# A change to a kernel

A Trainium2 kernel in raw Bass. Each change is traced through the code before it is run; then its result is given, and at the end why.

## The inputs

From the reference program:

~~~python
kernel_name = 'mk_xattn_ffn_d1_seqx_r4_0f6130'
~~~

The reference program's inputs, by name, type and shape:

~~~text
x: float32 [64, 128, 256]
ctx_768: float32 [64, 128, 192]
mask_BxS2_bk0: bool [64, 128]
L0_xattn_ln_x_g: float32 [192]
L0_xattn_ln_x_b: float32 [192]
L0_xattn_ln_l_g: float32 [256]
L0_xattn_ln_l_b: float32 [256]
L0_xattn_qn_g: float32 [64]
L0_xattn_kn_g: float32 [64]
L0_xattn_Wq: float32 [256, 256]
L0_xattn_Wkv: float32 [512, 192]
L0_xattn_Wlkv: float32 [512, 256]
L0_xattn_Wo: float32 [256, 256]
L0_xattn_bo: float32 [256]
L0_ffn_router_weight: float32 [32, 256]
L0_ffn_router_bias: float32 [32]
L0_ffn_gate_w: float32 [32, 128, 256]
L0_ffn_up_w: float32 [32, 128, 256]
L0_ffn_down_w: float32 [32, 256, 128]
L0_ffn_shared_gate_w: float32 [256, 256]
L0_ffn_shared_up_w: float32 [256, 256]
L0_ffn_shared_down_w: float32 [256, 256]
~~~

## The kernel

This version passes the check below. Parts that the changes do not touch are left out, as marked.

~~~python
import concourse.bass as bass
from concourse import mybir
from contextlib import ExitStack
P = 128
NB, D, DC = 64, 256, 192
H, DH = 4, 64
E, I, TOPK, NG = 32, 128, 4, 4
UNITS = NB // 2
T = NB * P
ROW = D + 2
TILES = (T * TOPK + E * (P - 1)) // P
SLOTS = 8
# ... lines 13 to 15 left out
KC = DC - P
LN_EPS, RMS_EPS = 1e-5, 1e-8
SCALE, ROUTE_SCALE = DH ** -0.5, 2.5
# ... lines 19 to 21 left out
class Unit:
    def __init__(self, i, par):
        self.i, self.par = i, par
        self.n = 2 * i + par
    def __add__(self, d):
        q, r = divmod(self.par + d, 2)
        return Unit(self.i + q, r)
    def exists(self):
        return 0 <= self.n < UNITS
def ge(eng, sem, value):
    if value > 0:
        eng.wait_ge(sem, value)
def upto(value, cap):
    return min(value, cap)
def at(start, n):
    return slice(start, start + n) if isinstance(start, int) else bass.ds(start, n)
def in_order(step, n):
    for s in range(n):
        step(Unit(s // 2, s % 2))
RSQRT_STEPS = 8
# ... lines 42 to 48 stand in the diff
IN_ARENA = 4
ER_DEPTH = 4
def build(nc, x, ctx, mask, ln_x_g, ln_x_b, ln_l_g, ln_l_b, qn_g, kn_g, wq, wkv, wlkv, wo, bo,
          rw, rb, gate, up, down, sgate, sup, sdown, out):
    fp32, bf16, i32, u8 = mybir.dt.float32, mybir.dt.bfloat16, mybir.dt.int32, mybir.dt.uint8
    ALU, ACT, AX = mybir.AluOpType, mybir.ActivationFunctionType, mybir.AxisListType.X
    lists = nc.dram_tensor("lists", [TILES * P, ROW], fp32).ap()
    expert_out = nc.dram_tensor("expert_out", [T * TOPK, D], fp32).ap()
    with ExitStack() as c:
        def sb(name, shape, dt=fp32):
            return c.enter_context(nc.sbuf_tensor(name, shape, dt))
        def pb(name, shape):
# ... lines 61 to 63 left out
        x1 = sb("x1", [P, NB, D])
        mr = sb("mr", [P, NB, 2])
        ident = sb("ident", [P, P])
        w_sg = sb("w_sg", [P, 2, 2 * P])
        w_su = sb("w_su", [P, 2, 2 * P])
        w_sd = sb("w_sd", [P, 2, D])
        arena = sb("arena", [P, E * 3 * D])
        used = [0]
        def part(*shape):
            n = 1
            for s in shape:
                n *= s
            v = arena[:, used[0]:used[0] + n]
            used[0] += n
            if len(shape) == 1:
                return v
            names = "abcd"[:len(shape)]
# ... lines 81 to 93 stand in the diff
        kT = part(4, 2, 2 * P)
        probs = part(2, H, 2 * P)
        probsT = part(2, 2, H * P)
        oT = part(D)
        vv = part(4 * 2, H, DH)
        spare = used[0]
        pay_mid = part(2, TOPK, ROW)
        late = 2 * E + 2 * 2 * P + 2 * TOPK * E + 2 * TOPK * ROW
        assert used[0] <= E * 3 * D - late, (used[0], E * 3 * D - late)
        used[0] = E * 3 * D - late
        w_r = part(2, E)
        n1T = part(2, 2 * P)
        wj = part(2, TOPK, E)
        pay_last = part(2, TOPK, ROW)
        early = E - -(-late // D)
        w_gu = arena[:, 0:E * 2 * D].rearrange("p (e k n) -> p e k n", e=E, k=2)
        w_dn = arena[:, E * 2 * D:E * 3 * D].rearrange("p (e n) -> p e n", e=E)
        pay = sb("pay", [P, 4, TOPK, ROW])
        mask_u8 = sb("mask_u8", [1, 4, 2, P], u8)
        mask_row = sb("mask_row", [1, 2, 2, 2, 2 * P], bf16)
        ones_row = sb("ones_row", [1, P], bf16)
# ... lines 115 to 121 stand in the diff
        stats = sb("stats", [P, 6, 6])
        mv = sb("mv", [P, 6, 2])
        va, ra, nb = sb("va", [P, 30]), sb("ra", [P, 30]), sb("nb", [P, 6])
        ry, rt = sb("ry", [P, 30]), sb("rt", [P, 30])
        nmax = sb("nmax", [P, 2, H])
        den, rden = sb("den", [P, 2, H]), sb("rden", [P, 2, H])
        esc = sb("esc", [P, 2, E])
        sc = sb("sc", [P, 2, E])
        sfc = sb("sfc", [P, 2, E])
        g8 = sb("g8", [P, 2, NG, 8])
        gs = sb("gs", [P, 2, 10])
        gr = sb("gr", [P, 2, 10])
# ... lines 134 to 141 left out
        before = sb("before", [P, 2, E], bf16)
# ... lines 143 to 152 left out
        history = sb("history", [P, UNITS, E])
# ... lines 154 to 164 left out
        hist_j = sb("hist_j", [P, UNITS * E], bf16)
# ... lines 166 to 168 left out
        ps = [pb(f"ps{n}", [P, 512]) for n in range(5)]
# ... lines 170 to 178 left out
        t_x, t_c, t_k, t_q, t_n = sem("t_x"), sem("t_c"), sem("t_k"), sem("t_q"), sem("t_n")
        e_x, e_c, e_k, e_q, e_n = sem("e_x"), sem("e_c"), sem("e_k"), sem("e_q"), sem("e_n")
        pa_full, pb_full, pc_full = sem("pa_full"), sem("pb_full"), sem("pc_full")
        pa_free, pb_free, pc_free = sem("pa_free"), sem("pb_free"), sem("pc_free")
        sq_full, ss_done, scaled = sem("sq_full"), sem("ss_done"), [sem("scaled0"), sem("scaled1")]
# ... lines 184 to 188 left out
        y_full, y_done = sem("y_full"), sem("y_done")
        pay_x, lg_full, lg_exp = sem("pay_x"), sem("lg_full"), sem("lg_exp")
# ... lines 191 to 198 left out
        ranks_read = sem("ranks_read")
# ... lines 200 to 205 left out
        rows = pay.rearrange("p a k n -> p (a k) n")
        xs = [rows[:, n, :] for n in range(SLOTS)]
        yy = [rows[:, SLOTS + n, 0:D] for n in range(SLOTS)]
# ... lines 209 to 228 left out
        def scaling(j):
            heads = raw[:, j, :].rearrange("p (g d) -> p g d", d=DH)
            return (heads, heads,
                    ra[:, 6 + 12 * j:18 + 12 * j].rearrange("p (g o) -> p g o", o=1).to_broadcast([P, 12, DH]))
        def paid(u):
            if u.n == UNITS - 1:
                return pay_last
            return pay_mid if u.n % 3 == 1 else pay[:, 0:2] if u.n % 3 == 0 else pay[:, 2:4]
        def slots(u):
            return slot[:, 3 if u.n == UNITS - 1 else u.n % 3]
# ... lines 239 to 253 left out
        def col(v, a, b):
            return v[a:b].rearrange("(p o) -> p o", o=1)
# ... lines 256 to 259 left out
        esum, e2 = part(2, D), part(2, 2, D)
        res = part(2, 2, D)
        late_set = [part(2 * D) for _ in range(4)]
# ... lines 263 to 274 left out
        @block.sync
        def _(sp):
            def load(u):
                ge(sp, hats, u.n - 1)
                ge(sp, mask_ready, u.n - 3)
                sp.dma_start(x1[:, at(2 * u.n, 2), :],
                             x[at(2 * u.n, 2)].rearrange("j p n -> p j n")).then_inc(loaded[u.par], 16)
                sp.dma_start(c_in[:, u.par], ctx[at(2 * u.n, 2)].rearrange("j p n -> p j n"))\
                  .then_inc(loaded[u.par], 16)
                sp.dma_start(mask_u8[0:1, u.n % 4], mask[0:1, at(2 * u.n, 2), :])\
                  .then_inc(loaded[u.par], 16)
            load(Unit(0, 0))
# ... lines 287 to 299 stand in the diff
            ):
                sp.dma_start(dst, src).then_inc(consts, 16)
            load(Unit(0, 1))
            for dst, src in ((w_sg, sgate), (w_su, sup), (w_sd, sdown)):
                sp.dma_start(dst[:, :, :], src.rearrange("(k p) n -> p k n", p=P)).then_inc(shared_in, 16)
            def blank_pages(at_page, n, signal):
                for m in range(0, n, FILL):
                    sp.dma_start(lists[at((at_page + m) * P, FILL * P), :].rearrange("(p k) n -> p k n", p=P),
                                 pad[:, :, :]).then_inc(signal, 16)
            def blank_unit(u):
                ge(sp, blank[u.par], BLANK_UNIT * u.i)
                blank_pages(2 * TOPK * u.n + E, 2 * TOPK, blank[u.par])
# ... lines 312 to 317 left out
            def step(s):
                if (s + 3).exists():
                    load(s + 3)
                if s.exists():
                    blank_unit(s)
                if (s + -2).exists() and s.exists():
# ... lines 324 to 327 left out
            in_order(step, UNITS + 2)
            sp.wait_ge(y_done, NB)
# ... lines 330 to 334 left out
            for b in range(3):
                sp.wait_ge(scat[b], scattered(b, UNITS))
            for par in range(2):
                sp.wait_ge(blank[par], BLANK_UNIT * UNITS // 2)
            sp.wait_ge(rows_ready, UNITS)
# ... lines 340 to 360 left out
            for v in range(UNITS):
                if v + ER_DEPTH < UNITS:
                    load_er(v + ER_DEPTH)
                store(v)
            for m in stored:
                sp.wait_ge(m, 16 * UNITS // 2)
        @block.gpsimd
        def _(pool):
            pool.memset(ident[:, :], 0.0).then_inc(q3, 1)
# ... lines 370 to 388 left out
            pool.affine_select(out=ident[:, :], in_=ident[:, :], compare_op=ALU.not_equal, fill=1.0,
# ... lines 390 to 410 left out
            def scatter(u):
                ge(pool, placed, u.n + 1)
                if (u + 2).exists():
                    pool.wait_ge(spread[u.par], 32 * (u.i + 1))
                ge(pool, rows_ready, u.n + 1)
                if u.n == 0:
                    pool.wait_ge(blank_start, 16 * E // FILL)
                ge(pool, blank[u.par], BLANK_UNIT * (u.i + 1))
                paced = (u + 4).exists()
                for j in range(2):
                    for k in range(TOPK):
                        if paced and (j, k) == (0, 2):
                            pool.wait_ge(pb_full, 2 * u.n + 10)
                        if paced and (j, k) == (0, 3):
                            pool.wait_ge(s_full, 2 * u.n + 8)
# ... lines 426 to 436 stand in the diff
            def step(s):
                a, r = s + 1, s + -3
                if a.exists():
                    add_bias(a)
                    mask_bias(a)
                if r.exists():
                    places(r)
                    scatter(r)
            mask_bias(Unit(0, 0))
            pool.wait_ge(consts, 16 * CONSTS)
            add_bias(Unit(0, 0))
            in_order(step, UNITS + 3)
# ... lines 449 to 455 left out
                scatter_tile(t, t % SLOTS)
        @block.tensor
        def _(pe):
            pe.wait_ge(consts, 16 * CONSTS)
            pe.wait_ge(made, MADE)
            def turn_inputs(u):
                pe.wait_ge(xhat, u.n + 1)
                ge(pe, e_k, 2 * u.n)
                for j in range(2):
                    for k in range(2):
                        m = pe.transpose(ps[0][:, k * D + j * P:k * D + (j + 1) * P],
                                         x_hat[:, j, k * P:(k + 1) * P], ident[:, :])
# ... lines 468 to 485 stand in the diff
                b = 2 * u.n + j
                pe.wait_ge(e_x, u.n + 1)
                tok = slice(j * P, (j + 1) * P)
                if j == 0:
# ... lines 490 to 507 stand in the diff
                tok = slice(j * P, (j + 1) * P)
# ... lines 509 to 515 stand in the diff
            def turn_k(u, j):
# ... lines 517 to 526 stand in the diff
                m.then_inc(t_k, 1)
            def turn_q(u):
                pe.wait_ge(e_k, 2 * u.n + 1)
                for k in range(2):
                    for j in range(2):
                        m = pe.transpose(ps[1][:, k * D + j * P:k * D + (j + 1) * P],
                                         raw[:, j, k * P:(k + 1) * P], ident[:, :])
                m.then_inc(t_q, 1)
            def scores(u, j):
                b = 2 * u.n + j
                pe.wait_ge(mask_ready, u.n + 1)
                pe.wait_ge(e_q, u.n + 1)
                pe.wait_ge(e_k, b + 1)
# ... lines 540 to 542 left out
                for ch in range(2):
                    for r in range(2):
                        rows = slice(r * DH, (r + 1) * DH)
                        m = pe.matmul(psS[:, r, ch], qT[rows, u.par, ch, j, :],
                                      kT[rows, 2 * u.par + j, ch, :], start=False, stop=ch == 1)
                m.then_inc(s_full, 1)
            def turn_probs(u, j):
                b = 2 * u.n + j
                pe.wait_ge(exp_done, b + 1)
                for key in range(2):
                    for g in range(H):
                        m = pe.transpose(psS[:, key].rearrange("p a n -> p (a n)")[:, g * P:(g + 1) * P],
                                         probs[:, j, g, key * P:(key + 1) * P], ident[:, :])
                m.then_inc(pt_full, 1)
            def mix_values(u, j):
                b = 2 * u.n + j
                pe.wait_ge(pt_ev, b + 1)
                pe.wait_ge(pc_free, b + 1)
                ge(pe, ot_ev, b)
                for ch in range(2):
                    for key in range(2):
                        for r in range(2):
                            g, h = 2 * r + ch, 2 * ch + r
                            m = pe.matmul(psO[r * DH:(r + 1) * DH, ch * P:(ch + 1) * P],
                                          vv[:, 4 * u.par + 2 * j + key, h, :], probsT[:, j, key, g * P:(g + 1) * P],
                                          start=key == 0, stop=key == 1)
                m.then_inc(pv_full, 1)
            def out_proj(u, j):
# ... lines 571 to 586 stand in the diff
                pe.wait_ge(ch_done, u.n + 1)
                pe.wait_ge(lg_exp, upto(u.n + 1, UNITS))
                pe.wait_ge(pc_free, upto(2 * u.n + 8, NB))
                pe.wait_ge(before_done, u.n + 1)
                for j in range(2):
                    o = ps[4][:, D + (2 + j) * E:D + (3 + j) * E]
                    pe.matmul(o, tri[:, :], chosen[:, u.par, j, :], start=True, stop=False)
                    if j == 1:
                        pe.matmul(o, ones_sq[:, :], chosen[:, u.par, 0, :], start=False, stop=False)
                    pe.matmul(o, ones_sq[:, :], before[:, u.par, :], start=False, stop=True)
                pe.matmul(ps[4][:, D + 4 * E:D + 5 * E], ones_sq[:, :], before[:, 1 - u.par, :],
                          start=True, stop=True).then_inc(pos_full, 1)
            def step(s):
                a, cc, r = s + 1, s + -2, s + -3
                scores(s, 0)
                if r.exists():
# ... lines 603 to 619 stand in the diff
                if a.exists():
                    turn_k(a, 0)
                turn_probs(s, 1)
# ... lines 623 to 638 stand in the diff
            turn_inputs(Unit(0, 1))
            in_order(step, UNITS)
            dbank = [psS[:, 0].rearrange("p a n -> p (a n)"), psS[:, 1].rearrange("p a n -> p (a n)")]
            def shared_turn(u):
                pe.wait_ge(nh, u + 1)
                ge(pe, nt_ev, u)
                for j in range(2):
                    for k in range(2):
                        m = pe.transpose(psO[:, k * D + j * P:k * D + (j + 1) * P],
                                         n1_of(u)[:, j, k * P:(k + 1) * P], ident[:, :])
                m.then_inc(nt_full, 1)
            def shared_up(u, mm):
                pe.wait_ge(nt_ev, u + 1)
                if u == 0:
                    pe.wait_ge(y_done, NB - 1 + mm)
# ... lines 654 to 667 left out
            def table_as_row():
                pe.wait_ge(table_made, 1)
                for q in range(NPT):
                    m = pe.matmul(ps[4][0:1, q * P:(q + 1) * P], tab_f[:, q:q + 1], ident[:, :], start=True, stop=True)
                m.then_inc(table_row, 1)
            last = Unit(UNITS // 2 - 1, 1)
# ... lines 674 to 699 left out
            pe.wait_ge(rows_ready, UNITS)
# ... lines 701 to 704 left out
            def turn_x(t, n):
                pe.wait_ge(xs_in[n], arrived(t))
                ge(pe, xst_ev, t - 1)
                for k in range(2):
                    m = pe.transpose(ps[n % 2][:, k * P:(k + 1) * P], xs[n][:, k * P:(k + 1) * P], ident[:, :])
# ... lines 710 to 746 left out
            for u in range(EARLY, UNITS + 1):
                if u < UNITS:
                    shared_up(u, 0)
                if u + 1 < UNITS:
                    shared_turn(u + 1)
                if u < UNITS:
# ... lines 753 to 756 left out
        def _(act):
            act.wait_ge(made, MADE)
            def normalise_x(u):
                act.wait_ge(dN, N_LINKS * (u.n + 1))
                ge(act, t_x, u.n)
                for j in range(2):
                    a = act.activation(x_hat[:, j, :], x1[:, at(2 * u.n + j, 1), :].rearrange("p a n -> p (a n)"),
                                       ACT.Identity, bias=nb[:, j:j + 1], scale=ra[:, j:j + 1])
                a.then_inc(xhat, 1)
            def normalise_c(u):
                ge(act, t_c, u.n)
                for j in range(2):
                    a = act.activation(c_hat[:, j, :], c_in[:, u.par, j, :],
                                       ACT.Identity, bias=nb[:, 2 + j:3 + j], scale=ra[:, 2 + j:3 + j])
                a.then_inc(hats, 1)
            def rows_to_scatter(u, j):
                if j == 0:
                    act.wait_ge(dN, N_LINKS * (u.n + 5))
                    if u.n != UNITS - 1:
                        ge(act, scat[u.n % 3], scattered(u.n % 3, u.n))
                many = 1 if (u + 2).exists() else TOPK
                act.activation(paid(u)[:, j, 0:many, 0:D], x1[:, at(2 * u.n + j, 1), :].to_broadcast([P, many, D]),
                               ACT.Identity, bias=nb[:, 4 + j:5 + j], scale=ra[:, 4 + j:5 + j]).then_inc(pay_x, 1)
            def inputs(u):
                act.wait_ge(t_x, u.n + 1)
                ge(act, pc_full, 2 * u.n)
                for k in range(2):
                    a = act.activation(lnT[:, k, :], ps[0][:, k * D:(k + 1) * D], ACT.Identity,
# ... lines 785 to 808 stand in the diff
                act.activation(vv[:, 4 * u.par + 2 * j + 1, :, 0:DH],
                               ps[4][:, 0:D].rearrange("p (h d) -> p h d", d=DH), ACT.Copy).then_inc(pc_free, 1)
            def exps(u, j):
                b = 2 * u.n + j
                act.wait_ge(m_done, b + 1)
                ge(act, pt_full, b - 1)
                for g in range(H):
                    a = act.activation(probs[:, j, g, :], psS[:, g // 2, g % 2], ACT.Exp,
                                       bias=nmax[:, j, g:g + 1], accum_out=den[:, j, g:g + 1])
                a.then_inc(den_done, 1)
            def weigh_probs(u, j):
                b = 2 * u.n + j
                act.wait_ge(rden_done, b + 1)
                for g in range(H):
                    a = act.activation(probs[:, j, g, :], probs[:, j, g, :], ACT.Copy, scale=rden[:, j, g:g + 1])
                a.then_inc(exp_done, 1)
            def probs_copy(u, j):
                b = 2 * u.n + j
                act.wait_ge(pt_full, b + 1)
                ge(act, pv_full, b - 1)
                for key in range(2):
                    a = act.activation(probsT[:, j, key, :], psS[:, key].rearrange("p a n -> p (a n)"), ACT.Copy)
                a.then_inc(pt_ev, 1)
            def o_copy(u, j):
                b = 2 * u.n + j
                act.wait_ge(pv_full, b + 1)
                ge(act, y_full, b)
                act.activation(oT, psO[:, 0:D], ACT.Copy).then_inc(ot_ev, 1)
# ... lines 837 to 847 stand in the diff
                ge(act, s_full, 2 * (u.n - 2) + j + 1)
                act.activation(kT[:, 2 * u.par + j].rearrange("p k n -> p (k n)"), ps[1 - j][:, :], ACT.Copy)\
                   .then_inc(e_k, 1)
            def q_copy(u):
                act.wait_ge(t_q, u.n + 1)
                act.activation(qT[:, u.par].rearrange("p k j n -> p (k j n)"), ps[1][:, :], ACT.Copy,
                               scale=gqk[:, 0:1]).then_inc(e_q, 1)
            def step(s):
                a, cc = s + 1, s + -2
                if cc.exists():
                    rows_to_scatter(cc, 0)
                    rows_to_scatter(cc, 1)
                exps(s, 0)
                if a.exists():
                    projected_q(a, 0)
# ... lines 863 to 877 stand in the diff
                o_copy(s, 0)
# ... lines 879 to 884 stand in the diff
                if a.exists():
                    k_copy(a, 1)
                    q_copy(a)
                    values_copy(a, 1)
                else:
                    rows_to_scatter(s + -1, 0)
                    rows_to_scatter(s + -1, 1)
                o_copy(s, 1)
                if (s + 2).exists():
                    inputs(s + 2)
            normalise_x(Unit(0, 0))
# ... lines 896 to 905 stand in the diff
            k_copy(Unit(0, 0), 1)
            act.wait_ge(gains, 2)
            q_copy(Unit(0, 0))
            inputs(Unit(0, 1))
            in_order(step, UNITS)
            def norm_again(u):
                ge(act, nt_full, u)
                for j in range(2):
                    b = 2 * u + j
                    a = act.activation(n1_of(u)[:, j, :], x1[:, b, :], ACT.Identity,
                                       bias=mr[:, b, 0:1], scale=mr[:, b, 1:2])
                a.then_inc(nh, 1)
            def turned(u):
                act.wait_ge(nt_full, u + 1)
                ge(act, sgu_full, 2 * u)
                act.activation(shared_set(u)[1], psO[:, :], ACT.Copy).then_inc(nt_ev, 1)
# ... lines 922 to 925 left out
            last = Unit(UNITS // 2 - 1, 1)
            act.wait_ge(scat[1], scattered(1, UNITS - 1))
            norm_again(0)
            turned(0)
            for u in range(EARLY):
                if u + 1 < EARLY:
                    if u + 1 == IN_ARENA:
                        act.wait_ge(scat[2], scattered(2, UNITS))
# ... lines 934 to 936 left out
                if u == 1:
                    act.wait_ge(blank_start, 16 * E // FILL)
                    for par in range(2):
                        act.wait_ge(blank[par], BLANK_UNIT * UNITS // 2)
# ... lines 941 to 955 left out
            def rows_copy(t, n):
                act.wait_ge(xst_full, t + 1)
                ge(act, gu_full, t - 1)
                act.activation(xsT[:, n % 2, :], ps[n % 2][:, 0:D], ACT.Copy).then_inc(xst_ev, 1)
            def weights_copy(t, n, e):
                ge(act, gu_full, t - 1)
                act.activation(w_now[n % 2], w_gu[:, at(e, 1)].rearrange("p a k n -> p (a k) n"), ACT.Copy)\
# ... lines 963 to 988 left out
            for u in range(EARLY, UNITS):
                if u + 1 < UNITS:
                    norm_again(u + 1)
                shared_silu(u, 0)
                if u + 1 < UNITS:
# ... lines 994 to 996 left out
        def _(dve):
# ... lines 998 to 1005 left out
            def parts_of(run):
                return run.exists(), (run + -4).exists()
            def input_statistics(run):
                ge(dve, loaded[run.par], 48 * (run.i + 1))
                for j in range(2):
                    dve.bn_stats(stats[:, j, :], x1[:, at(2 * run.n + j, 1), :].rearrange("p a n -> p (a n)"))
                    m = dve.bn_stats(stats[:, 2 + j, :], c_in[:, run.par, j, :])
                m.then_inc(dI, 1)
            def x1_statistics(run):
                link, n = chain(dN, N_LINKS, run)
                new, old = parts_of(run)
                if old:
                    u = run + -4
                    ge(dve, y_done, 2 * u.n + 2)
# ... lines 1020 to 1022 left out
                else:
                    link(dve.bn_stats(stats[:, 4, :], c_in[:, run.par, 0, :]))
                if new:
                    ge(dve, dI, run.n + 1)
# ... lines 1027 to 1029 left out
            def square_sums(u, j):
                b = 2 * u.n + j
                dve.wait_ge(sq_full, b + 1)
                dve.tensor_reduce(va[:, 6 + 12 * j:18 + 12 * j],
                                  sq[:, j, :].rearrange("p (g d) -> p g d", d=DH), AX, ALU.add).then_inc(ss_done, 1)
            def norms(run):
                link, n = chain(dN, N_LINKS, run)
                n[0] = 2
                new, old = parts_of(run)
                heads = run + -2
# ... lines 1040 to 1044 left out
                if heads.exists():
                    dve.wait_ge(ss_done, 2 * heads.n + 2)
                    v = va[:, 6:30]
                    m = dve.tensor_scalar(v, v, 1.0 / DH, RMS_EPS * RMS_EPS, ALU.mult, ALU.max)
                link(m)
                lo = 0 if new else 4
                top = 30 if heads.exists() else hi
                ge(dve, hats, upto(run.n, UNITS))
                ge(dve, pay_x, 2 * (run.n - 4))
                rsqrt(link, ra[:, lo:top], va[:, lo:top], ry[:, lo:top], rt[:, lo:top])
                if old:
                    u = run + -4
                    dve.scalar_tensor_tensor(mr[:, at(2 * u.n, 2), 0], mv[:, 4:6, 0], -1.0, ra[:, 4:6], ALU.mult, ALU.mult)
                    dve.tensor_copy(mr[:, at(2 * u.n, 2), 1:2], ra[:, 4:6].rearrange("p (j o) -> p j o", o=1))
                link(dve.scalar_tensor_tensor(nb[:, lo:hi], mv[:, lo:hi, 0], -1.0, ra[:, lo:hi], ALU.mult, ALU.mult))
# ... lines 1060 to 1065 stand in the diff
                dve.wait_ge(s_full, b + 1)
                ge(dve, exp_done, b - 1)
                dve.tensor_reduce(nmax[:, j, :], psS[:, :, :, :].rearrange("p r k n -> p (r k) n"), AX, ALU.max,
                                  negate=True).then_inc(m_done, 1)
            def invert_sums(u, j):
                b = 2 * u.n + j
                dve.wait_ge(den_done, b + 1)
                dve.reciprocal(rden[:, j, :], den[:, j, :]).then_inc(rden_done, 1)
            def residual(u, j):
                b = 2 * u.n + j
                dve.wait_ge(y_full, b + 1)
                dve.wait_ge(biased, u.n + 1)
                xb = x1[:, at(b, 1), :].rearrange("p a n -> p (a n)")
                dve.tensor_tensor(xb, xb, ps[2 + j][:, 0:D], ALU.add).then_inc(y_done, 1)
            def top_scores(u):
                link, n = chain(dR, R_LINKS, u)
                dve.wait_ge(lg_exp, u.n + 1)
                link(dve.tensor_scalar(esc[:, :, :], esc[:, :, :], 1.0, None, ALU.add))
                link(dve.reciprocal(sc[:, :, :], esc[:, :, :]))
# ... lines 1085 to 1126 left out
            def read_ranks(u):
# ... lines 1128 to 1132 left out
                dve.tensor_scalar(need_i[:, :], ps[4][:, D + 4 * E:D + 5 * E], float(P - 1), None, ALU.add)\
                   .then_inc(ranks_read, 1)
            def assign(u):
# ... lines 1136 to 1138 left out
                dve.wait_ge(ranks_read, u.n + 1)
# ... lines 1140 to 1160 left out
                n[0] = A_LINKS
                link(dve.tensor_tensor(code2[:, :, :], code[:, :, :], chosen[:, u.par], ALU.mult))
                for j in range(2):
                    m = dve.max(c8[:, j, :], code2[:, j, :])
                link(m)
                for j in range(2):
                    for k in range(TOPK):
                        m = dve.scalar_tensor_tensor(wj[:, j, k, :], code2[:, j, :], c8[:, j, k:k + 1], wts[:, j, :],
                                                     ALU.is_equal, ALU.mult, accum_out=paid(u)[:, j, k, D:D + 1])
                link(m)
                dve.tensor_scalar(slots(u), c8[:, :, 0:TOPK], -1.0, None, ALU.add).then_inc(rows_ready, 1)
                assert n[0] == R_LINKS, n[0]
# ... lines 1173 to 1178 stand in the diff
                    assign(r)
# ... lines 1180 to 1187 stand in the diff
                    square_sums(a, 0)
                    square_sums(a, 1)
                maxima(s, 1)
                if any(parts_of(run)) or a.exists():
                    norms(run)
                invert_sums(s, 1)
                if a.exists():
                    scale_heads(a, 0)
                    scale_heads(a, 1)
                if cc.exists():
                    top_scores(cc)
                residual(s, 0)
                if cc.exists():
# ... lines 1201 to 1204 left out
            input_statistics(Unit(0, 0))
            x1_statistics(Unit(0, 0))
            norms(Unit(0, 0))
            dve.wait_ge(consts, 16 * CONSTS)
# ... lines 1209 to 1212 left out
            input_statistics(Unit(0, 1))
            x1_statistics(Unit(0, 1))
            norms(Unit(0, 1))
            input_statistics(Unit(1, 0))
# ... lines 1217 to 1222 left out
            in_order(step, UNITS)
# ... lines 1224 to 1238 left out
            last = Unit(UNITS // 2 - 1, 1)
# ... lines 1240 to 1313 left out
            for u in range(EARLY, UNITS + 1):
                if u < UNITS:
# ... lines 1316 to 1319 left out
                while summed < min(u, (u - EARLY + 1) * UNITS // (UNITS - EARLY + 1)):
                    sum_rows(summed)
                    summed += 1
            assert summed == UNITS
def kernel(x, ctx_768, mask_BxS2_bk0, L0_xattn_ln_x_g, L0_xattn_ln_x_b, L0_xattn_ln_l_g, L0_xattn_ln_l_b,
# ... lines 1325 to 1332 left out
    arrays = dict(
        x=x, ctx=ctx_768, mask=np.asarray(mask_BxS2_bk0).reshape(1, NB, P),
        ln_x_g=L0_xattn_ln_x_g, ln_x_b=L0_xattn_ln_x_b, ln_l_g=L0_xattn_ln_l_g, ln_l_b=L0_xattn_ln_l_b,
        qn_g=L0_xattn_qn_g, kn_g=L0_xattn_kn_g,
        wq=np.asarray(L0_xattn_Wq).T, wkv=np.asarray(L0_xattn_Wkv).T, wlkv=np.asarray(L0_xattn_Wlkv).T,
# ... lines 1338 to 1347 left out
    out = nc.dram_tensor("out_0", (NB, P, D), mybir.dt.float32, kind="ExternalOutput").ap()
# ... lines 1349 to 1352 left out
~~~

## The check

Each version is built for the chip and then run in the instruction-level simulator with its race detector on. The run must end, and the outputs must be finite and agree with the reference within bounds. A version can fail by a data race, a semaphore race, a deadlock, NaN or inf, wrong values, a read of memory that it has not written, or a refusal by the build. The simulator fills memory that was never written with NaN and refuses most reads of bytes that still belong to an earlier tile. The race detector takes semaphore waits and drains, with what follows from them, as order. Queue order serves between TensorE's matmuls and transposes, except in the row-tile case below; on another engine it does not order a compute instruction's write after an earlier compute instruction's read, whatever the distance. It also counts as data races, when nothing orders them, two engines on one PSUM bank and 32-partition quadrant, reads included; two matmuls from different row tiles of one tiling mode into one bank and quadrant; and two Pool instructions in which different Q7 cores both read or both write the same 16 partitions, the cores being counted from each operand's start partition. A wait on an engine's compute instruction covers its earlier compute instructions. Most reads of SBUF or PSUM bytes last written under another tensor's name are refused, padding included.

## Change 1, to the kernel above

~~~diff
--- before.py
+++ after.py
@@ -42,7 +42,7 @@
 N_LINKS = 4 + RSQRT_STEPS
 G_LINKS, C_LINKS, A_LINKS, R_LINKS = 8, 13, 20, 23
 BLANK_UNIT = 16 * 2 * TOPK // FILL
-CONSTS = 20
+CONSTS = 26
 MADE = 16
 DESTS = 16
 EARLY = 7
@@ -81,13 +81,13 @@
             return v.rearrange(f"p ({' '.join(names)}) -> p {' '.join(names)}",
                                **dict(zip(names, shape)))
         w_lat = part(2, 3 * D)
-        w_ctx = part(2, 2 * D)
+        w_ctx = part(3, 2 * D)
         w_o = part(2, D)
         c_in = part(2, 2, DC)
         x_hat = part(2, D)
         c_hat = part(2, DC)
         lnT = part(2, 2 * P)
-        cT = part(2, 2 * P)
+        cT = part(3, P)
         sq = part(2, 3 * D)
         raw = part(2, 3 * D)
         qT = part(2, 2, 2, P)
@@ -115,7 +115,7 @@
         ones_sq = sb("ones_sq", [P, P], bf16)
         tri = sb("tri", [P, P], bf16)
         gl, bl = sb("gl", [P, 2]), sb("bl", [P, 2])
-        gx, bx = sb("gx", [P, 2]), sb("bx", [P, 2])
+        gx, bx = sb("gx", [P, 3]), sb("bx", [P, 3])
         gqk = sb("gqk", [P, 3])
         bo_b = sb("bo_b", [P, D])
         rb_b = sb("rb_b", [P, 1, E])
@@ -287,13 +287,16 @@
             for dst, src in (
                 (w_lat[:, :, 0:D], wq.rearrange("(k p) n -> p k n", p=P)),
                 (w_lat[:, :, D:3 * D], wlkv.rearrange("(k p) n -> p k n", p=P)),
-                (w_ctx[:, 0, :], wkv[0:P, :]), (w_ctx[0:KC, 1, :], wkv[P:DC, :]),
+                (w_ctx[:, 0, :], wkv[0:P, :]), (w_ctx[:, 1, :], wkv[KC:DC, :]),
+                (w_ctx[0:KC, 2, :], wkv[P:DC, :]), (w_ctx[KC:P, 2, :], wkv[0:KC, :]),
                 (w_o, wo.rearrange("(k p) n -> p k n", p=P)),
                 (w_r, rw.rearrange("(k p) n -> p k n", p=P)),
                 (gl[:, 0:1], col(ln_l_g, 0, P)), (gl[:, 1:2], col(ln_l_g, P, D)),
                 (bl[:, 0:1], col(ln_l_b, 0, P)), (bl[:, 1:2], col(ln_l_b, P, D)),
-                (gx[:, 0:1], col(ln_x_g, 0, P)), (gx[0:KC, 1:2], col(ln_x_g, P, DC)),
-                (bx[:, 0:1], col(ln_x_b, 0, P)), (bx[0:KC, 1:2], col(ln_x_b, P, DC)),
+                (gx[:, 0:1], col(ln_x_g, 0, P)), (gx[:, 1:2], col(ln_x_g, KC, DC)),
+                (gx[0:KC, 2:3], col(ln_x_g, P, DC)), (gx[KC:P, 2:3], col(ln_x_g, 0, KC)),
+                (bx[:, 0:1], col(ln_x_b, 0, P)), (bx[:, 1:2], col(ln_x_b, KC, DC)),
+                (bx[0:KC, 2:3], col(ln_x_b, P, DC)), (bx[KC:P, 2:3], col(ln_x_b, 0, KC)),
                 (gqk[0:DH, 1:2], col(qn_g, 0, DH)), (gqk[DH:P, 1:2], col(qn_g, 0, DH)),
                 (gqk[0:DH, 2:3], col(kn_g, 0, DH)), (gqk[DH:P, 2:3], col(kn_g, 0, DH)),
                 (bo_b[:, :], wide(bo)), (rb_b[:, 0, :], wide(rb)),
@@ -426,11 +429,11 @@
                         if paced and (j, k) == (1, 0):
                             pool.wait_ge(pv_full, 2 * u.n + 7)
                         if paced and (j, k) == (1, 1):
+                            pool.wait_ge(y_full, 2 * u.n + 7)
+                        if paced and (j, k) == (1, 2):
                             pool.wait_ge(pt_full, 2 * u.n + 8)
-                        if paced and (j, k) == (1, 2):
+                        if paced and (j, k) == (1, 3):
                             pool.wait_ge(pv_full, 2 * u.n + 8)
-                        if paced and (j, k) == (1, 3):
-                            pool.wait_ge(y_full, 2 * u.n + 7)
                         pool.indirect_dma_start(
                             lists, bass.IndirectOffsetOnAxis(ap=slots(u)[:, j, k:k + 1], axis=0),
                             paid(u)[:, j, k, :], None).then_inc(scat[u.n % 3], 16)
@@ -468,18 +471,20 @@
                 m.then_inc(t_x, 1)
                 pe.wait_ge(hats, u.n + 1)
                 ge(pe, e_q, u.n)
-                for j in range(2):
-                    pe.transpose(ps[1][:, j * P:(j + 1) * P], c_hat[:, j, 0:P], ident[:, :])
-                    m = pe.transpose(ps[1][0:KC, D + j * P:D + (j + 1) * P], c_hat[:, j, P:DC], ident[:, :])
+                hat = c_hat.rearrange("p j n -> p (j n)")
+                for q in range(3):
+                    m = pe.transpose(ps[1][:, q * P:(q + 1) * P], hat[:, q * P:(q + 1) * P], ident[:, :])
                 m.then_inc(t_c, 1)
             def turn_n1(u):
                 pe.wait_ge(pay_x, 2 * u.n + 2)
-                pe.wait_ge(e_x, upto(u.n + 4, UNITS))
-                pe.wait_ge(e_k, upto(2 * u.n + 6, NB))
+                pe.wait_ge(y_done, upto(2 * u.n + 3, NB))
+                pe.wait_ge(pa_free, upto(2 * u.n + 7, NB))
+                pe.wait_ge(e_k, upto(2 * u.n + 4, NB))
                 ge(pe, e_n, u.n)
+                bank = ps[2] if (u + 2).exists() else ps[0]
                 for j in range(2):
                     for k in range(2):
-                        m = pe.transpose(ps[0][:, k * D + j * P:k * D + (j + 1) * P],
+                        m = pe.transpose(bank[:, k * D + j * P:k * D + (j + 1) * P],
                                          paid(u)[:, j, 0, k * P:(k + 1) * P], ident[:, :])
                 m.then_inc(t_n, 1)
             def project_q(u, j):
@@ -490,18 +495,18 @@
                     ge(pe, y_done, 2 * u.n - 3)
                 ge(pe, pa_free, b)
                 for k in range(2):
-                    m = pe.matmul(ps[2][:, :], lnT[:, k, tok], w_lat[:, k, 0:2 * D], start=k == 0, stop=k == 1)
+                    m = pe.matmul(ps[2 - 2 * j][:, :], lnT[:, k, tok], w_lat[:, k, 0:2 * D], start=k == 0, stop=k == 1)
                 m.then_inc(pa_full, 1)
-            def project_kv(u, j):
-                b = 2 * u.n + j
+            def project_kv(u):
                 pe.wait_ge(e_c, u.n + 1)
-                tok = slice(j * P, (j + 1) * P)
-                if j == 0:
-                    ge(pe, y_done, 2 * (u.n - 1))
-                ge(pe, pb_free, b)
-                pe.matmul(ps[3][:, :], cT[:, 0, tok], w_ctx[:, 0, :], start=True, stop=False)
-                pe.matmul(ps[3][:, :], cT[0:KC, 1, tok], w_ctx[0:KC, 1, :], start=False, stop=True)\
-                  .then_inc(pb_full, 1)
+                ge(pe, y_done, 2 * (u.n - 1))
+                ge(pe, pb_free, 2 * u.n)
+                for j in range(2):
+                    pe.matmul(ps[3 - 2 * j][:, :], cT[:, 2 * j, :], w_ctx[:, j, :], start=True, stop=False)
+                for j in range(2):
+                    rows = slice(j * KC, (j + 1) * KC)
+                    m = pe.matmul(ps[3 - 2 * j][:, :], cT[rows, 1, :], w_ctx[rows, 2, :], start=False, stop=True)
+                m.then_inc(pb_full, 2)
             def project_v(u, j):
                 b = 2 * u.n + j
                 pe.wait_ge(e_x, u.n + 1)
@@ -509,7 +514,6 @@
                 ge(pe, pc_free, b)
                 if j == 0:
                     ge(pe, ranks_read, u.n - 3)
-                ge(pe, lg_exp, u.n - 3 + j)
                 for k in range(2):
                     m = pe.matmul(ps[4][:, 0:D], lnT[:, k, tok], w_lat[:, k, 2 * D:3 * D], start=k == 0, stop=k == 1)
                 m.then_inc(pc_full, 1)
@@ -517,10 +521,9 @@
                 bank = ps[1 - j]
                 pe.wait_ge(scaled[j], u.n + 1)
                 if j == 0:
-                    pe.wait_ge(e_c, u.n + 1)
+                    pe.wait_ge(pb_free, 2 * u.n + 2)
                 else:
-                    pe.wait_ge(e_x, u.n + 1)
-                    ge(pe, e_n, u.n - 2)
+                    pe.wait_ge(pa_free, 2 * u.n + 2)
                 for k in range(2):
                     pe.transpose(bank[:, k * D:k * D + P], raw[:, j, 2 * D + k * P:2 * D + (k + 1) * P], ident[:, :])
                     m = pe.transpose(bank[:, k * D + P:(k + 1) * D], raw[:, j, D + k * P:D + (k + 1) * P], ident[:, :])
@@ -571,16 +574,27 @@
                 b = 2 * u.n + j
                 pe.wait_ge(ot_ev, b + 1)
                 pe.wait_ge(pb_free, upto(2 * u.n + 4, NB))
+                if j == 0:
+                    pe.wait_ge(pa_free, upto(2 * u.n + 3, NB))
+                    ge(pe, e_n, u.n - 1)
+                else:
+                    ge(pe, lg_exp, u.n - 1)
                 for k in range(2):
                     m = pe.matmul(ps[2 + j][:, 0:D], oT[:, k * P:(k + 1) * P], w_o[:, k, :], start=k == 0, stop=k == 1)
                 m.then_inc(y_full, 1)
+            def logits_at(u):
+                return ps[3][:, 0:2 * E] if (u + 2).exists() else ps[4][:, D:D + 2 * E]
             def logits(u):
                 pe.wait_ge(e_n, u.n + 1)
-                ge(pe, ranks_read, u.n)
-                pe.wait_ge(pc_free, upto(2 * u.n + 7, NB))
+                if (u + 2).exists():
+                    pe.wait_ge(y_done, 2 * u.n + 4)
+                    pe.wait_ge(pb_free, upto(2 * u.n + 7, NB))
+                else:
+                    ge(pe, ranks_read, u.n)
+                    pe.wait_ge(pc_free, NB)
                 for j in range(2):
                     for k in range(2):
-                        m = pe.matmul(ps[4][:, D + j * E:D + (j + 1) * E], n1T[:, k, j * P:(j + 1) * P], w_r[:, k, :],
+                        m = pe.matmul(logits_at(u)[:, j * E:(j + 1) * E], n1T[:, k, j * P:(j + 1) * P], w_r[:, k, :],
                                       start=k == 0, stop=k == 1)
                 m.then_inc(lg_full, 1)
             def positions(u):
@@ -603,17 +617,17 @@
                     positions(r)
                 if a.exists():
                     project_q(a, 0)
-                    project_kv(a, 0)
+                    project_kv(a)
                     project_q(a, 1)
                 turn_probs(s, 0)
                 if cc.exists():
                     turn_n1(cc)
                 if a.exists():
-                    project_kv(a, 1)
+                    project_v(a, 0)
                 scores(s, 1)
+                mix_values(s, 0)
                 if a.exists():
-                    project_v(a, 0)
-                mix_values(s, 0)
+                    project_v(a, 1)
                 if cc.exists():
                     logits(cc)
                 out_proj(s, 0)
@@ -623,16 +637,16 @@
                 if a.exists():
                     turn_k(a, 1)
                     turn_q(a)
-                    project_v(a, 1)
                 mix_values(s, 1)
                 if (s + 2).exists():
                     turn_inputs(s + 2)
                 out_proj(s, 1)
             turn_inputs(Unit(0, 0))
-            for j in range(2):
-                project_q(Unit(0, 0), j)
-                project_kv(Unit(0, 0), j)
-                project_v(Unit(0, 0), j)
+            project_q(Unit(0, 0), 0)
+            project_kv(Unit(0, 0))
+            project_q(Unit(0, 0), 1)
+            project_v(Unit(0, 0), 0)
+            project_v(Unit(0, 0), 1)
             turn_k(Unit(0, 0), 0)
             turn_k(Unit(0, 0), 1)
             turn_q(Unit(0, 0))
@@ -785,24 +799,33 @@
                                        bias=bl[:, k:k + 1], scale=gl[:, k:k + 1])
                 a.then_inc(e_x, 1)
                 act.wait_ge(t_c, u.n + 1)
-                act.activation(cT[:, 0, :], ps[1][:, 0:D], ACT.Identity, bias=bx[:, 0:1], scale=gx[:, 0:1])
-                act.activation(cT[0:KC, 1, :], ps[1][0:KC, D:2 * D], ACT.Identity,
-                               bias=bx[0:KC, 1:2], scale=gx[0:KC, 1:2]).then_inc(e_c, 1)
+                for q, g in ((0, 0), (1, 2), (2, 1)):
+                    a = act.activation(cT[:, q, :], ps[1][:, q * P:(q + 1) * P], ACT.Identity,
+                                       bias=bx[:, g:g + 1], scale=gx[:, g:g + 1])
+                a.then_inc(e_c, 1)
             def projected_q(u, j):
                 b = 2 * u.n + j
                 act.wait_ge(pa_full, b + 1)
                 ge(act, ss_done, b - 1)
-                act.activation(sq[:, j, 0:2 * D], ps[2][:, :], ACT.Square)
+                a = act.activation(sq[:, j, 0:2 * D], ps[2 - 2 * j][:, :], ACT.Square)
+                if j == 1:
+                    a.then_inc(sq_full, 1)
                 ge(act, t_q, u.n)
-                act.activation(raw[:, j, 0:2 * D], ps[2][:, :], ACT.Copy).then_inc(pa_free, 1)
+                act.activation(raw[:, j, 0:2 * D], ps[2 - 2 * j][:, :], ACT.Copy).then_inc(pa_free, 1)
             def projected_kv(u, j):
                 b = 2 * u.n + j
                 act.wait_ge(pb_full, b + 1)
-                act.activation(sq[:, j, 2 * D:3 * D], ps[3][:, 0:D], ACT.Square).then_inc(sq_full, 1)
-                act.activation(raw[:, j, 2 * D:3 * D], ps[3][:, 0:D], ACT.Copy)
+                bank = ps[3 - 2 * j]
+                if j == 1:
+                    ge(act, ss_done, b - 1)
+                a = act.activation(sq[:, j, 2 * D:3 * D], bank[:, 0:D], ACT.Square)
+                if j == 0:
+                    a.then_inc(sq_full, 1)
+                ge(act, t_q, u.n)
+                act.activation(raw[:, j, 2 * D:3 * D], bank[:, 0:D], ACT.Copy)
                 ge(act, pv_full, 2 * u.n - 3 + j)
                 act.activation(vv[:, 4 * u.par + 2 * j, :, 0:DH],
-                               ps[3][:, D:2 * D].rearrange("p (h d) -> p h d", d=DH), ACT.Copy).then_inc(pb_free, 1)
+                               bank[:, D:2 * D].rearrange("p (h d) -> p h d", d=DH), ACT.Copy).then_inc(pb_free, 1)
             def values_copy(u, j):
                 b = 2 * u.n + j
                 act.wait_ge(pc_full, b + 1)
@@ -837,11 +860,13 @@
             def n1_copy(u):
                 act.wait_ge(t_n, u.n + 1)
                 ge(act, lg_full, u.n)
-                act.activation(n1T.rearrange("p k n -> p (k n)"), ps[0][:, :], ACT.Copy).then_inc(e_n, 1)
+                act.activation(n1T.rearrange("p k n -> p (k n)"), (ps[2] if (u + 2).exists() else ps[0])[:, :], ACT.Copy)\
+                   .then_inc(e_n, 1)
             def logit_exp(u):
                 act.wait_ge(lg_full, u.n + 1)
                 ge(act, ch_done, u.n)
-                act.activation(esc[:, :, :].rearrange("p j e -> p (j e)"), ps[4][:, D:D + 2 * E], ACT.Exp,
+                act.activation(esc[:, :, :].rearrange("p j e -> p (j e)"),
+                               ps[3][:, 0:2 * E] if (u + 2).exists() else ps[4][:, D:D + 2 * E], ACT.Exp,
                                scale=-1.0).then_inc(lg_exp, 1)
             def k_copy(u, j):
                 act.wait_ge(t_k, 2 * u.n + j + 1)
@@ -863,15 +888,14 @@
                 weigh_probs(s, 0)
                 if a.exists():
                     projected_kv(a, 0)
+                    projected_kv(a, 1)
+                probs_copy(s, 0)
+                if a.exists():
                     projected_q(a, 1)
-                probs_copy(s, 0)
                 if cc.exists():
                     n1_copy(cc)
-                if a.exists():
-                    projected_kv(a, 1)
                 if (s + 2).exists():
                     normalise_x(s + 2)
-                    normalise_c(s + 2)
                 if a.exists():
                     values_copy(a, 0)
                 exps(s, 1)
@@ -879,6 +903,8 @@
                 weigh_probs(s, 1)
                 if cc.exists():
                     logit_exp(cc)
+                if (s + 2).exists():
+                    normalise_c(s + 2)
                 if a.exists():
                     k_copy(a, 0)
                 probs_copy(s, 1)
@@ -896,10 +922,12 @@
             normalise_c(Unit(0, 0))
             act.wait_ge(consts, 16 * CONSTS)
             inputs(Unit(0, 0))
-            for j in range(2):
-                projected_q(Unit(0, 0), j)
-                projected_kv(Unit(0, 0), j)
-                values_copy(Unit(0, 0), j)
+            projected_q(Unit(0, 0), 0)
+            projected_kv(Unit(0, 0), 0)
+            projected_kv(Unit(0, 0), 1)
+            projected_q(Unit(0, 0), 1)
+            values_copy(Unit(0, 0), 0)
+            values_copy(Unit(0, 0), 1)
             normalise_x(Unit(0, 1))
             normalise_c(Unit(0, 1))
             k_copy(Unit(0, 0), 0)
@@ -1060,6 +1088,7 @@
                 assert n[0] == N_LINKS
             def scale_heads(u, j):
                 dve.wait_ge(pb_free, 2 * u.n + j + 1)
+                dve.wait_ge(pa_free, 2 * u.n + j + 1)
                 dve.tensor_tensor(*scaling(j), ALU.mult).then_inc(scaled[j], 1)
             def maxima(u, j):
                 b = 2 * u.n + j
@@ -1173,6 +1202,8 @@
             def step(s):
                 a, cc, r = s + 1, s + -2, s + -3
                 run = s + 3
+                if run.exists():
+                    input_statistics(run)
                 maxima(s, 0)
                 if r.exists():
                     read_ranks(r)
@@ -1180,8 +1211,6 @@
                 invert_sums(s, 0)
                 if r.exists():
                     find_slots(r)
-                if run.exists():
-                    input_statistics(run)
                 if any(parts_of(run)):
                     x1_statistics(run)
                 if a.exists():
~~~

### Trace

1. Hunks in order.
- CONSTS goes 20 to 26.
- `w_ctx` becomes 3x512, `cT` 3x128, and `gx`, `bx` three columns, with the loads that fill them.
- The pool pacing waits in `scatter` are reordered.
- `turn_inputs` transposes `c_hat` in three flat blocks.
- `turn_n1` moves to ps[2] (ps[0] for the last two units), with new waits.
- `project_q` j=1 goes to ps[0]. `project_kv` covers both j, in ps[3] and ps[1], with `then_inc(pb_full, 2)`.
- `project_v` loses its `lg_exp` wait. `turn_k` waits on `pb_free` and `pa_free`.
- `out_proj` gains waits. `logits` moves to ps[3] (ps[4] for the last two units).
- The PE step and prologue are reordered.
- ACT: `inputs`, `projected_q`, `projected_kv`, `n1_copy` and `logit_exp` follow the banks. The step is reordered, and `normalise_c(s + 2)` moves behind `logit_exp(cc)`.
- DVE: `scale_heads` gains a `pa_free` wait, and `input_statistics(run)` moves to the head of the step.

2. Constants. The `w_ctx` loads go from 2 to 4, `gx` from 2 to 4 and `bx` from 2 to 4, which is six more: 26.
Arena: w_lat 1536, w_ctx 1536, w_o 512, c_in 768, x_hat 512, c_hat 384, lnT 512, cT 384, sq 1536, raw 1536, qT 1024, kT 2048, probs 2048, probsT 2048, oT 256, vv 2048, pay_mid 2064. The sum is 20752 floats.
`late` is 64+512+256+2064 = 2896, so the limit is 24576-2896 = 21680. The assertion holds with 928 floats (3712 bytes) over. Where `esum` and `late_set` start is left out.

3. Do the context blocks carry the right channels? KC=64. Flat block 0 is j0 channels 0..127. Block 1 holds j0 128..191 on partitions 0..63 and j1 0..63 on 64..127. Block 2 is j1 64..191.
The gains `((0, 0), (1, 2), (2, 1))` pick gx columns loaded with 0..127, then {128..191, 0..63}, then 64..191. The weights in `w_ctx[:, 0]`, `[:, 2]` and `[:, 1]` match the same split. Every partition of column 2 is loaded. The values agree.

4. Row tiles. In `project_kv` the half-row matmuls use rows 0..63 into ps[3] and rows 64..127 into ps[1]. Two different row tiles of one tiling mode never meet in one bank here, and both operands start at 0 or 64.
`then_inc(pb_full, 2)`: the Trainium skill gives compute increments as 1, but no printed tool message refuses 2. The waits for 2a+1 and 2a+2 are both met by the jump, so the count itself is sound. A small doubt about the build remains.

5. Bank ps[2] at a middle step s, with a=s+1 and cc=s-2. `project_q(a,0)` waits `y_done` 2s-1, which is `residual(s-1,0)`. `turn_n1(cc)` waits `pa_free` 2cc+7 = 2a+1, the `projected_q(a,0)` read. `out_proj(s,0)` waits `e_n` s-1, which is `n1_copy(cc)`. All three hand-overs are ordered.

6. Bank ps[3]. `project_kv(a)` waits `y_done` 2s, so `residual(s-1,1)` is over. `logits(cc)` waits `pb_free` 2cc+7 = 2a+1. `out_proj(s,1)` waits `lg_exp` s-1, the exponent of cc. At s=31, cc=29 still satisfies `(u + 2).exists()`, so only units 30 and 31 in the tail use ps[0] and ps[4].

7. Banks ps[0] and ps[1]. `project_q(a,1)` follows `e_x` a+1, and `project_kv(a)` follows `e_c` a+1. `turn_k(a,0)` waits `pb_free` 2a+2 and `turn_k(a,1)` waits `pa_free` 2a+2. `turn_q` waits `e_k` 2a+1. With logits out of ps[4] during the loop, the dropped `lg_exp` wait in `project_v` guards nothing there; `ranks_read` s-2 still covers `read_ranks(s-3)`.

8. SBUF side. For j=0, `sq_full` rises after `projected_kv(a,0)`, with the q square already issued. For j=1 it rises after `projected_q(a,1)`, with the kv square issued. `square_sums(a,0)` and `(a,1)` wait 2a+1 and 2a+2, so both sees are complete. `ss_done` b-1 guards `sq`, and `t_q` guards `raw`. `scale_heads` now needs both `pb_free` and `pa_free`. `vv` is guarded by `pv_full` 2a-3+j.

9. The moved `normalise_c`: does anything that `weigh_probs(s,1)` depends on wait for it? It increments `hats` once per unit. In `norms(run)` stands `ge(dve, hats, upto(run.n, UNITS))`, placed there because `rsqrt` rewrites `ra` and the last line rewrites `nb`, which `normalise_c` reads. With run=s+3 the wait is for `hats` s+3, that is, units 0 to s+2 all normalised.

10. First trip, s=0. The ACT prologue runs `normalise_c(Unit(0, 0))` and `normalise_c(Unit(0, 1))`, so `hats` is 2 on entry to the loop.
DVE issues `maxima(s, 1)`, then `norms(run)` with run=3, then `invert_sums(s, 1)`. Unit 3 exists, so the guard is true, and `norms` blocks until `hats` is 3.
The third increment is `normalise_c` of unit 2, in ACT step 0. The new order there is `exps(s, 1)`, `o_copy(s, 0)`, `weigh_probs(s, 1)`, `logit_exp` (absent), `normalise_c(s + 2)`.

11. `weigh_probs(0,1)` begins with `act.wait_ge(rden_done, b + 1)`, b=1, so it needs `rden_done` 2. Its source is `dve.reciprocal(...).then_inc(rden_done, 1)` in `invert_sums(0,1)`, which stands behind the blocked `norms`.
ACT therefore waits for DVE's `invert_sums(0,1)`, and DVE waits for ACT's `normalise_c(2)`. Each engine takes its stream in program order, so neither can pass its wait. The old order put `normalise_c(s + 2)` before `exps(s, 1)`, which had no such dependence.

12. Could the cycle be avoided by another schedule? Both waits and both increments are printed, and neither engine's order depends on timing. Steps 0 to 28 all have it, and step 0 meets it. DVE reaches `norms` normally: `square_sums(1,1)` gets `sq_full` from ACT, and `maxima(0,1)` gets `scores(0,1)` after `probs_copy(0,0)`. Moving `input_statistics(run)` earlier does not bear on this.

13. Pool pacing. `y_full` 2u+7 before `pt_full` 2u+8 follows PE's order of `out_proj(s,0)` then `turn_probs(s,1)`. It is never reached, because the hang comes first.

14. Weighing. Bank hand-overs and values close on printed waits. The increment of 2 leaves a slight chance of a build refusal. The ACT and DVE cycle over `hats` and `rden_done` in the first loop step is certain on every schedule, so the forecast is a deadlock.

Verdict before the run: it deadlocks (chance of passing: 3 in 100).

### Result

The version deadlocked.

~~~text
DeadlockException: Deadlock detected!
simulate(): machine quiescent with 27 timeline(s) still parked — deadlock:
  core 0 I-107: parked on SemWait { wait: SyncWait { sync_type: semaphore, id: 107, ant_name: Some("hats"), wait_mode: sem_ge_imm, wait_value: Some(3), wait_reg: None }, receive_overhead_ns: 0 }
  core 0 I-1492: parked on SemWait { wait: SyncWait { sync_type: semaphore, id: 129, ant_name: Some("s_full"), wait_mode: sem_ge_imm, wait_value: Some(3), wait_reg: None }, receive_overhead_ns: 35 }
  core 0 I-17128: parked on SemWait { wait: SyncWait { sync_type: semaphore, id: 133, ant_name: Some("rden_done"), wait_mode: sem_ge_imm, wait_value: Some(2), wait_reg: None }, receive_overhead_ns: 8 }
[cut]
~~~

## Trying a fix

Steps 9 to 11 found this. I-107 is the wait of `norms` for `hats` 3, I-1492 is parked on `s_full` 3, and I-17128 is `weigh_probs(0,1)` on `rden_done` 2. The list is cut. Issuing `invert_sums(s, 1)` before `norms(run)` breaks the cycle and keeps the later `normalise_c`.

~~~diff
--- before.py
+++ after.py
@@ -1218,7 +1218,7 @@
                     square_sums(a, 1)
                 maxima(s, 1)
+                invert_sums(s, 1)
                 if any(parts_of(run)) or a.exists():
                     norms(run)
-                invert_sums(s, 1)
                 if a.exists():
                     scale_heads(a, 0)
~~~

`invert_sums(s, 1)` needs only `den_done` from `exps(s, 1)`, and nothing ACT does up to there needs this step's `norms`. Then `weigh_probs(s, 1)`, `logit_exp` and `normalise_c` run, and `hats` releases `norms`. The `den_done` wait also covers the previous read of `rden`. `turn_k` still follows `logits` on PE, so no new cycle appears. The remaining risk is a hidden race, or an arena overlap in left-out lines; passing is likely. Chance of passing: 77 in 100.

The patched version passed the check.

The patched version passes; a chip run was not made. The patch cures the cycle: both waits stay. It gives up `norms(run)` starting before `exps(s, 1)` ends, since the `den_done` wait now stands ahead. "I-107 is the wait of `norms`" is unproven: `load` of unit 4 also waits for `hats` 3, and the low number makes `load` likelier. In that case the wait of `norms` lies in the part of the list that is cut. No left-out fault showed.

## Why change 1 failed

The deciding rule comes from the code, and the runs bear it out: on in-order streams, a wait must not stand before an instruction that the awaited increment depends on, directly or through other engines. Before the change, `normalise_c(s + 2)` stood ahead of `exps(s, 1)` so its increment did not depend on `invert_sums(s, 1)`. A chip would hang too (not run): the Trainium skill's page on debugging hangs names unsatisfiable semaphore waits as a cause, and no timing breaks this cycle.

The trace in hindsight. The forecast of a deadlock was right. Step 11 decided it, joining the `hats` wait of steps 9 and 10 to `rden_done`.

Step 12 is false in "Steps 0 to 28 all have it": the steps are 0 to 29. At s=29, `norms` still runs for the old unit 28 and waits for `hats` 32, whose last increment is `normalise_c` of unit 31 in that same step.

Step 12's claim that `scores(0,1)` comes through also rested partly on left-out lines inside `scores`. The parked `rden_done` 2 wait settles it: ACT had passed `exps(0,1)`, which waits for `m_done` 2, so DVE had finished `maxima(0,1)`, and `norms` comes next.

Step 4's doubt about `then_inc(pb_full, 2)` is settled for the build and simulator: the failing version ran, and the patched version keeps it and passes. No second fault showed.

To carry over. When an instruction that signals another engine is moved later in its stream, list each wait it now stands behind, and check that none is released, directly or through other engines, by an instruction which the other engine issues after its wait for that signal.
